# A change to a kernel

A Trainium2 kernel in raw Bass. Each change is traced through the code before it is run; then its result is given, and at the end why.

## The inputs

From the reference program:

~~~python
kernel_name = 'mk_seq_postln_d1_jaxref_r8_88e634'
~~~

The reference program's inputs, by name, type and shape:

~~~text
L0_attn_hidden_states: float32 [4, 512, 256]
L0_attn_Wq: float32 [256, 256]
L0_attn_Wk: float32 [256, 256]
L0_attn_Wv: float32 [256, 256]
L0_attn_Wb: float32 [256, 8]
L0_attn_conv_q: float32 [256, 4]
L0_attn_conv_k: float32 [256, 4]
L0_attn_conv_v: float32 [256, 4]
L0_attn_norm_w: float32 [32]
L0_attn_Wo: float32 [256, 256]
L0_ffn_Wr: float32 [256, 8]
L0_ffn_Wg: float32 [8, 256, 176]
L0_ffn_Wu: float32 [8, 256, 176]
L0_ffn_Wd: float32 [8, 176, 256]
~~~

## The kernel

This version passes the check below. Parts that the changes do not touch are left out, as marked.

~~~python
from contextlib import ExitStack
import concourse.bass as bass
from concourse import mybir
F32 = mybir.dt.float32
F32R = mybir.dt.float32r
I32 = mybir.dt.int32
ALU = mybir.AluOpType
ACT = mybir.ActivationFunctionType
AX = mybir.AxisListType
P = 128
B, T, D = 4, 512, 256
H, DH, TAPS = 8, 32, 4
HG, HL = 2, 4
C = 32
NC = T // C
G = HG * NC
KT = D // P
TT = T // P
E, I, TOP = 8, 176, 2
F = E * I
FT = F // P
BANK = 512
L2_EPS, RMS_EPS, LN_EPS = 1e-6, 1e-5, 1e-5
# ... lines 24 to 30 stand in the diff
    return ap.rearrange("p (g i) -> p g i", i=C)
def along(ap, n):
# ... lines 33 to 39 stand in the diff
        return ctx.enter_context(nc.semaphore(name))
    with ctx:
# ... lines 42 to 46 left out
        wd_hi, wd_lo = (sb(f"wd_{s}", [P, FT, D], F32R) for s in ("hi", "lo"))
# ... lines 48 to 51 left out
        ident = sb("ident", [P, P])
        eye = sb("eye", [P, C])
        causal = sb("causal", [P, C])
        before = sb("before", [P, E, E])
        xT_hi, xT_lo = (sb(f"xT_{s}", [P, KT, T], F32R) for s in ("hi", "lo"))
        y = sb("y", [P, 3, HG * T])
        tok = sb("tok", [P, 3, G * C])
# ... lines 59 to 76 stand in the diff
        h = sb("h", [P, F])
        hT_hi, hT_lo = (sb(f"hT_{s}", [P, 2, 4, P], F32R) for s in ("hi", "lo"))
        stats2, mv2 = sb("stats2", [P, TT, 6]), sb("mv2", [P, TT, 2])
# ... lines 80 to 96 stand in the diff
        of_hi, of_lo = (w[:].rearrange("p k t -> p (k t)") for w in (xT_hi, xT_lo))
        yout = x2
# ... lines 99 to 105 left out
        PIECES = list(pieces())
        slots = [h[:, k * KT * 2 * I:(k + 1) * KT * 2 * I] for k in range(2)]
        def slot(j):
            hi = PIECES[j][0]
            n = hi.shape[1] * hi.shape[2]
# ... lines 111 to 117 stand in the diff
        py = ctx.enter_context(nc.psum_tensor("py", [P, BANK], F32))
        paf = pa[:].rearrange("p r n -> p (r n)")
        pa64 = paf.rearrange("p (g n) -> p g n", n=2 * C)
        names = """ld_x ld_res ld_small ld_w ld_slot0 ld_slot1 st_out
# ... lines 122 to 125 left out
            mm3_done qe_done pu_done mt_done bdM_done qet_done bdQe_done s_done rec_done o_ready
# ... lines 127 to 144 stand in the diff
                sp.dma_start(out[bass.ds(b, 1), :, :].rearrange("o (t p) n -> p (o t) n", p=P), yout[:]).then_inc(s["st_out"], 16)
            load_x(0)
# ... lines 147 to 157 left out
            for j, (hi, lo, src, n) in enumerate(PIECES):
                if j >= 2:
                    sp.wait_ge(s["stage_free"], j - 1)
                if j < E:
                    for half, w in enumerate(src):
# ... lines 163 to 177 stand in the diff
        def _(pe):
            def three(dst, a_hi, a_lo, b_hi, b_lo, first, last):
                pe.matmul(dst, a_hi, b_hi, start=first, stop=False)
                pe.matmul(dst, a_hi, b_lo, start=False, stop=False)
                return pe.matmul(dst, a_lo, b_hi, start=False, stop=last)
# ... lines 183 to 189 stand in the diff
                    last.then_inc(s["xT_ready"], 1)
            def projections(b):
                pe.wait_ge(s["xT_lo_done"], KT * (b + 1))
                for n in range(7):
# ... lines 194 to 196 left out
                    for k in range(KT):
                        if n == 0:
                            a, c = wb_hi[:, k, :], wb_lo[:, k, :]
                        else:
                            j, hg = divmod(n - 1, HG)
                            a, c = (w[:, k, j, hg * P:(hg + 1) * P] for w in (w_hi, w_lo))
# ... lines 203 to 215 stand in the diff
                pe.wait_ge(s["bdT_done"], b + 1)
# ... lines 217 to 220 left out
                pe.wait_ge(s["bdKt_done"], b + 1)
                for r in range(4):
                    pe.wait_ge(s["wu_done"], 4 * b + r + 1)
# ... lines 224 to 230 stand in the diff
                    pe.wait_ge(s["n_done"], 4 * b + r + 1)
# ... lines 232 to 238 stand in the diff
                for c in range(1, NC - 1):
                    pe.wait_ge(s["s_done"], (NC - 1) * b + c)
                    for hg in range(HG):
# ... lines 242 to 247 stand in the diff
                for hg in range(HG):
                    for c in range(NC):
                        last = pe.matmul(pa[:, 2 + hg, c * C:(c + 1) * C], bd2[:, hg * NC + c, :, :].rearrange("p h i -> p (h i)"), S[:, hg, c, :], start=True, stop=True)
                    last.then_inc(s["o_ready"], 1)
            def out_projection(b):
                pe.wait_ge(s["otok_done"], HG * (b + 1))
                pe.wait_ge(s["of_lo_done"], b + 1)
                for t in range(TT):
                    for hg in range(HG):
                        at = hg * T + t * P
                        last = three(pa[:, t, 0:D], of_hi[:, at:at + P], of_lo[:, at:at + P], wo_hi[:, hg, :], wo_lo[:, hg, :], hg == 0, hg == HG - 1)
                    last.then_inc(s["wo_ready"], 1)
            def router(b):
# ... lines 261 to 266 left out
                for t in range(TT):
                    for k in range(KT):
# ... lines 269 to 332 stand in the diff
                for q in range(HL):
                    rows = slice(q * C, q * C + C)
# ... lines 335 to 342 stand in the diff
            def taps_and_silu(b):
                act.wait_ge(s["proj_free"], 7 * b + 1)
                act.activation(blocks_of_beta(th), btr.rearrange("p (c r) -> p r c", r=C)[:, 0:HG, :], ACT.Tanh, scale=0.5).then_inc(s["th_done"], 1)
                for j in range(3):
                    for hg in range(HG):
                        n = HG * j + hg
                        act.wait_ge(s["proj_ready"], 7 * b + n + 2)
                        act.activation(y[:, j, hg * T:(hg + 1) * T], pa[:, (n + 3) % 4, :], ACT.Copy,
                                       scale=taps[:, j, hg, TAPS - 1:TAPS]).then_inc(s["tap_done"], 1)
# ... lines 352 to 357 stand in the diff
            def silu(b, j):
# ... lines 359 to 372 stand in the diff
                    act.wait_ge(s["mm2_done"], 4 * b + r + 1)
                    act.activation(WU[:, 8 * r:8 * r + 8, :], pa64[:, 8 * r:8 * r + 8, :], ACT.Copy).then_inc(s["wu_done"], 1)
                for r in range(4):
                    act.wait_ge(s["m_done"], 4 * b + r + 1)
                    act.activation(Nst[:, 8 * r:8 * r + 8, :], pa64[:, 8 * r:8 * r + 8, C:2 * C], ACT.Copy).then_inc(s["n_done"], 1)
                act.wait_ge(s["mm4_done"], 4 * (b + 1))
                act.wait_ge(s["pm_done"], b + 1)
# ... lines 380 to 386 stand in the diff
                act.wait_ge(s["qet_done"], b + 1)
                spread(bd2, QeT, s["bdQe_done"])
# ... lines 389 to 394 stand in the diff
                if b is not FIRST:
                    act.wait_ge(s["gu_ready"], TT * E * b)
                for k in range(KT):
                    act.wait_ge(s["x2T_ready"], KT * b + k + 1)
# ... lines 399 to 417 stand in the diff
            def high_parts(part):
# ... lines 419 to 440 stand in the diff
                k_rs, q_rs = rs[:, 0:G], rs[:, G:2 * G]
                pool.wait_ge(s["rs_done"], b + 1)
                pool.tensor_tensor(blocks(kn), blocks(tok[:, 0, :]), along(k_rs, C), ALU.mult).then_inc(s["norm_done"], 1)
                pool.wait_ge(s["norm_done"], 4 * b + 1)
                pool.tensor_tensor(R[:, :, 0:C], blocks(kn), along(nbeta[:], C), ALU.mult).then_inc(s["norm_done"], 1)
                pool.tensor_tensor(blocks(qn), blocks(tok[:, 1, :]), along(q_rs, C), ALU.mult).then_inc(s["norm_done"], 1)
                pool.wait_ge(s["tok_done"], 3 * (b + 1))
                pool.tensor_tensor(R[:, :, C:2 * C], blocks(tok[:, 2, :]), along(beta[:], C), ALU.mult).then_inc(s["norm_done"], 1)
            def mask_p(b):
                pool.wait_ge(s["pt_done"], b + 1)
# ... lines 451 to 457 stand in the diff
            def settled(ins):
                own[0] += 1
                ins.then_inc(s["pool_a"], 1)
# ... lines 461 to 468 left out
            pool.affine_select(out=before[:], in_=before[:], compare_op=ALU.is_gt, fill=0.0, base=0, pattern=[[1, E], [-1, E]], channel_multiplier=0).then_inc(s["const_ok"], 1)
            def low_parts(part):
# ... lines 471 to 487 stand in the diff
                def __init__(self, semaphore, per_batch):
                    self.sem, self.per, self.n, self.b = semaphore, per_batch, 0, 0
                def begin(self, b, n=0):
                    self.b, self.n = b, n
                def __call__(self, ins):
                    self.n += 1
                    ins.then_inc(self.sem, 1)
# ... lines 495 to 501 stand in the diff
                o(dve.tensor_scalar(i, i, -1.0, MAGIC, ALU.mult, ALU.add))
# ... lines 503 to 512 left out
            def moments(o, st, m, var):
                o(dve.tensor_tensor(m[:, :, 0], st[:, :, 1], st[:, :, 4], ALU.add))
                o(dve.tensor_tensor(m[:, :, 1], st[:, :, 1], st[:, :, 4], ALU.subtract))
                o(dve.tensor_tensor(var, st[:, :, 2], st[:, :, 5], ALU.add))
                o.wait()
                o(dve.tensor_scalar(var, var, 1.0 / D, LN_EPS, ALU.mult, ALU.add))
                o(dve.scalar_tensor_tensor(m[:, :, 1], m[:, :, 1], 0.25, m[:, :, 1], ALU.mult, ALU.mult))
                o(dve.tensor_scalar(m[:, :, 0], m[:, :, 0], 0.5, None, ALU.mult))
                o.wait()
# ... lines 522 to 528 stand in the diff
            def convolve(b):
                dve.wait_ge(s["proj_ready"], 7 * b + 1)
                dve.transpose(btr, pa[:, 2, :]).then_inc(s["proj_free"], 1)
                for j in range(3):
                    last = [0, 0]
                    for shift in range(1, TAPS):
                        for hg in range(HG):
                            n = HG * j + hg
# ... lines 537 to 580 stand in the diff
                own(dve.tensor_copy(X[:, C::2 * C + 2], A[:, C::2 * C + 2]))
                size = 2
                while size < C:
                    pairs = C // (2 * size)
                    rows = min(size, 8)
# ... lines 586 to 591 stand in the diff
                                at = slice(hi + r0, hi + r0 + rows)
                                if half == 0:
                                    left, right = A3[:, at, lo:hi], X3[:, lo:hi, lo:hi]
                                else:
# ... lines 596 to 601 stand in the diff
                                o3 = Y3(k, size)[:, r0:r0 + rows, :] if half == 0 else X3[:, hi + r0:hi + r0 + rows, lo:hi]
# ... lines 603 to 608 stand in the diff
                    dve.wait_ge(s["mm4_done"], 4 * b + r + 1)
                    gs = slice(8 * r, 8 * r + 8)
# ... lines 611 to 617 stand in the diff
                    dve.tensor_tensor(blocks(Qe)[:, gs, :], pa64[:, gs, 0:C], blocks(qn)[:, gs, :], ALU.add).then_inc(s["qe_done"], 1)
# ... lines 619 to 625 left out
                for c in range(1, NC - 1):
# ... lines 627 to 645 stand in the diff
                dve.wait_ge(s["ld_res"], 16 * (b + 1))
                if b is not FIRST:
# ... lines 648 to 656 left out
                for t in range(TT):
                    if t == TT - 1:
# ... lines 659 to 668 stand in the diff
                    dve.wait_ge(s["x2T_hi_done"], KT * b + k + 1)
                    dve.tensor_tensor(x2T_lo[:, k, :], pa[:, k, :], wide(x2T_hi[:, k, :]), ALU.subtract).then_inc(s["x2T_lo_done"], 1)
# ... lines 671 to 680 left out
                own.wait()
# ... lines 682 to 695 stand in the diff
                own(dve.tensor_reduce(row[:, 1, :], rank[:], AX.X, ALU.add))
                own.wait()
# ... lines 698 to 722 stand in the diff
                    for u in range(TT):
                        ins = dve.tensor_scalar(yout[:, u, :], yout[:, u, :], mv2[:, u, 0:1], rs2[:, u:u + 1], ALU.subtract, ALU.mult)
# ... lines 725 to 751 left out
            dve.tensor_tensor(w_lo[:], stage, wide(w_hi[:]), ALU.subtract)
            dve.tensor_tensor(wr_lo[:], wr_raw[:], wide(wr_hi[:]), ALU.subtract)
# ... lines 754 to 784 stand in the diff
# ... lines 785 to 796 left out
~~~

## The check

Each version is built for the chip and then run in the instruction-level simulator with its race detector on. The run must end, and the outputs must be finite and agree with the reference within bounds. A version can fail by a data race, a semaphore race, a deadlock, NaN or inf, wrong values, a read of memory that it has not written, or a refusal by the build. The simulator fills memory that was never written with NaN and refuses most reads of bytes that still belong to an earlier tile.

## Change 1, to the kernel above

~~~diff
--- before.py
+++ after.py
@@ -24,7 +24,8 @@
 MAGIC = float(0x5F3759DF)
 HT_CHUNKS = [(0, 4), (4, 8), (8, FT)]
 NHT = len(HT_CHUNKS)
-DVE_ATTENTION, DVE_EXPERTS = 145, 25
+STEPS = TT * E + 4
+DVE_PREPARE, DVE_MIX, DVE_EXPERTS = 28, 117, 25
 def wide(ap):
     return ap.bitcast(F32)
 def blocks(ap):
@@ -33,7 +34,7 @@
     return ap.unsqueeze(2).broadcast_to((ap.shape[0], ap.shape[1], n))
 def build(nc, x, wq, wk, wv, wb, cq, ck, cv, norm_w, wo, wr, wg, wu, wd, out):
     ctx = ExitStack()
-    FIRST = 0
+    FIRST, LAST = 0, B - 1
     def sb(name, shape, dt=F32):
         return ctx.enter_context(nc.sbuf_tensor(name, shape, dt))
     def sem(name):
@@ -59,18 +60,19 @@
         big = sb("big", [P, 2 * G * C])
         bd1 = sb("bd1", [P, G, HL, C])
         bd2 = sb("bd2", [P, G, HL, C])
+        zb = sb("zb", [P, G * C])
         R = sb("R", [P, G, 2 * C])
         A = sb("A", [P, C * C])
         X = sb("X", [P, C * C])
-        Y = sb("Y", [P, 256])
         beta, nbeta, th = sb("beta", [P, G]), sb("nbeta", [P, G]), sb("th", [P, G])
         ss, rs, rt = sb("ss", [P, 2 * G]), sb("rs", [P, 2 * G]), sb("rt", [P, 2 * G])
         ri = sb("ri", [P, 2 * G], I32)
+        so, ro, to = sb("so", [P, G]), sb("ro", [P, G]), sb("to", [P, G])
+        io = sb("io", [P, G], I32)
         x2 = sb("x2", [P, TT, D])
         stats, mv = sb("stats", [P, TT, 6]), sb("mv", [P, TT, 2])
         x2T_hi, x2T_lo = (sb(f"x2T_{s}", [P, KT, T], F32R) for s in ("hi", "lo"))
         lg, pr = sb("lg", [P, TT, E]), sb("pr", [P, TT, E])
-        pair, tie = sb("pair", [P, TT, E, E]), sb("tie", [P, TT, E, E])
         rank, cw = sb("rank", [P, TT, E]), sb("cw", [P, TT, E])
         row = sb("row", [P, 4, TT])
         sg = sb("sg", [P, 2, I])
@@ -80,17 +82,19 @@
         va2, rs2, rt2 = sb("va2", [P, TT]), sb("rs2", [P, TT]), sb("rt2", [P, TT])
         ri2 = sb("ri2", [P, TT], I32)
         xin = y[:, 0, :].rearrange("p (t n) -> p t n", t=TT)
-        knf, QeT = y[:, 0, :], y[:, 0, :]
-        pt, otok = y[:, 1, :], y[:, 1, :]
-        TTr, on = y[:, 2, :], y[:, 2, :]
-        kn, Mx, of = tok[:, 0, :], tok[:, 0, :], tok[:, 0, :]
-        qn, Qe = tok[:, 1, :], tok[:, 1, :]
-        Mt = tok[:, 2, :]
-        xres = tok[:, 2, :].rearrange("p (t n) -> p t n", t=TT)
-        btr, sq, prod = big[:, 0:T], big[:], big[:]
+        sq = y[:].rearrange("p j n -> p (j n)")
+        btr = y[:, 2, 0:T]
+        xres = y[:, 2, :].rearrange("p (t n) -> p t n", t=TT)
+        kn, TTr, Mx, QeT = (tok[:, 0, :] for _ in range(4))
+        qn, Qe = (tok[:, 1, :] for _ in range(2))
+        knf, pt = (tok[:, 2, :] for _ in range(2))
+        Mt, otok, of = (zb[:] for _ in range(3))
+        Y = zb[:, 0:256]
+        pair, tie = (zb[:, j * TT * E * E:(j + 1) * TT * E * E].rearrange("p (t e f) -> p t e f", t=TT, e=E) for j in range(2))
         rhs1 = big[:].rearrange("p (g n) -> p g n", n=2 * C)
+        prod = big[:]
         Nst, PU = (big[:, j * G * C:(j + 1) * G * C].rearrange("p (g n) -> p g n", n=C) for j in range(2))
-        sqo = big[:, G * C:2 * G * C]
+        on, sqo = big[:, 0:G * C], big[:, G * C:2 * G * C]
         x1 = big[:, 0:TT * D].rearrange("p (t n) -> p t n", t=TT)
         WU = R
         S = A[:].rearrange("p (r c n) -> p r c n", r=HG, c=NC)
@@ -111,7 +115,16 @@
             return slots[j % 2][:, 0:n].rearrange("p (t n) -> p t n", t=hi.shape[1])
         def loaded(j):
             return 16 * sum(2 if i < E else 1 for i in range(j % 2, j + 1, 2))
-        BETWEEN = [range(0, 4), range(4, 8), range(8, 11), range(11, 14)]
+        BETWEEN = [range(0, 2), range(2, 6), range(6, 10), range(10, 14)]
+        def earlier(b, k):
+            return not isinstance(b, int) or b >= k
+        TRANSPOSE_AT = {4: (0, 0), 7: (0, 1), 1: (1, 2)}
+        DOWN_AT = {5: (0, 0), 0: (1, 1), 2: (1, 2)}
+        def due(table, n):
+            t, e = divmod(n, E)
+            if e in table and 0 <= t - table[e][0] < TT:
+                return t - table[e][0], table[e][1]
+            return None
         pa = ctx.enter_context(nc.psum_tensor("pa", [P, 4, BANK], F32))
         pg = [ctx.enter_context(nc.psum_tensor(f"pg{i}", [P, BANK], F32)) for i in range(2)]
         ph = ctx.enter_context(nc.psum_tensor("ph", [P, BANK], F32))
@@ -127,18 +140,25 @@
             otok_done sqo_done ro_done on_done of_done of_hi_done of_lo_done wo_ready x1_done pm_done down_done x2_done
             x2T_ready x2T_hi_done x2T_lo_done lg_ready lm_done exp_done cw_done
             gu_ready silu2_done h_done hT_ready hT_hi_done hT_lo_done y1_done out_ok
-            dve_a dve_m pool_a""".split()
+            dve_p dve_a dve_m pool_a""".split()
         s = {n: sem(n) for n in names}
+        def steps(step, first, last):
+            if step:
+                for n in range(first, last):
+                    step(n)
         block = ctx.enter_context(nc.Block())
         stage_loads = E + 1
         @block.sync
         def _(sp):
             def load_x(b):
                 if b is not FIRST:
-                    sp.wait_ge(s["bdQe_done"], b)
+                    sp.wait_ge(s["rs_done"], b)
                 sp.dma_start(xin[:], x[bass.ds(b, 1), :, :].rearrange("o (t p) n -> p (o t) n", p=P)).then_inc(s["ld_x"], 16)
             def load_res(b):
-                sp.wait_ge(s["bdM_done"], b + 1)
+                if b is not LAST:
+                    sp.wait_ge(s["tok_done"], 3 * (b + 2))
+                else:
+                    sp.wait_ge(s["x1_done"], b)
                 sp.dma_start(xres[:], x[bass.ds(b, 1), :, :].rearrange("o (t p) n -> p (o t) n", p=P)).then_inc(s["ld_res"], 16)
             def store(b):
                 sp.wait_ge(s["out_ok"], (b + 1))
@@ -163,15 +183,17 @@
                         sp.dma_start(slot(j)[:, :, half * I:(half + 1) * I], w.rearrange("(t p) n -> p t n", p=P)).then_inc(s[f"ld_slot{j % 2}"], 16)
                 else:
                     sp.dma_start(slot(j), src.rearrange("(t p) n -> p t n", p=P)).then_inc(s[f"ld_slot{j % 2}"], 16)
-                if j == BETWEEN[2][-1]:
-                    load_res(0)
-            load_x(1)
-            with sp.Fori(1, B - 1) as b:
+                if j == 1:
+                    load_x(1)
+            load_res(0)
+            load_x(2)
+            with sp.Fori(1, B - 2) as b:
+                load_res(b)
+                load_x(b + 2)
                 store(b - 1)
+            for b in range(B - 2, B):
                 load_res(b)
-                load_x(b + 1)
-            store(B - 2)
-            load_res(B - 1)
+                store(b - 1)
             store(B - 1)
             sp.wait_ge(s["st_out"], 16 * B)
         @block.tensor
@@ -183,7 +205,9 @@
             def x_transposes(b):
                 pe.wait_ge(s["ld_x"], 16 * (b + 1))
                 if b is not FIRST:
-                    pe.wait_ge(s["cw_done"], b)
+                    pe.wait_ge(s["proj_free"], 7 * b)
+                if earlier(b, 2):
+                    pe.wait_ge(s["cw_done"], b - 1)
                 for k in range(KT):
                     for t in range(TT):
                         last = pe.transpose(pa[:, k, t * P:(t + 1) * P], xin[:, t, k * P:(k + 1) * P], ident[:])
@@ -203,13 +227,16 @@
                         last = three(dst, a, c, xT_hi[:, k, :], xT_lo[:, k, :], k == 0, k == KT - 1)
                     last.then_inc(s["proj_ready"], 1)
             def gram(b):
-                pe.wait_ge(s["proj_free"], 7 * (b + 1))
+                if b is not LAST:
+                    pe.wait_ge(s["proj_free"], 7 * (b + 2))
+                else:
+                    pe.wait_ge(s["cw_done"], b)
                 pe.wait_ge(s["rhs1_done"], b + 1)
                 pe.wait_ge(s["bdK_done"], b + 1)
                 for g in range(G):
                     last = pe.matmul(pa64[:, g, :], bd1[:, g, :, :].rearrange("p h i -> p (h i)"), rhs1[:, g, :], start=True, stop=True)
                 last.then_inc(s["mm1_done"], 1)
-            def solve(b, between):
+            def solve(b):
                 pe.wait_ge(s["norm_done"], 4 * (b + 1))
                 pe.wait_ge(s["A_done"], b + 1)
                 pe.wait_ge(s["pt_done"], b + 1)
@@ -224,7 +251,6 @@
                     for g in range(8 * r, 8 * r + 8):
                         last = pe.matmul(pa64[:, g, :], bd2[:, g, :, :].rearrange("p h i -> p (h i)"), WU[:, g, :], start=True, stop=True)
                     last.then_inc(s["mm4_done"], 1)
-                between()
                 pe.wait_ge(s["bdP_done"], b + 1)
                 for r in range(4):
                     pe.wait_ge(s["m_done"], 4 * b + r + 1)
@@ -232,7 +258,7 @@
                     for g in range(8 * r, 8 * r + 8):
                         last = pe.matmul(pa64[:, g, :], bd2[:, g, :, :].rearrange("p h i -> p (h i)"), WU[:, g, :], start=True, stop=True)
                     last.then_inc(s["mm3_done"], 1)
-            def recurrence(b):
+            def recurrence(b, step):
                 pe.wait_ge(s["qe_done"], 4 * (b + 1))
                 pe.wait_ge(s["pu_done"], 4 * (b + 1))
                 pe.wait_ge(s["bdM_done"], b + 1)
@@ -242,6 +268,7 @@
                         at = (c % 2) * HG * C + hg * C
                         last = pe.matmul(pa[:, 0, at:at + C], bd1[:, hg * NC + c, :, :].rearrange("p h i -> p (h i)"), S[:, hg, c, :], start=True, stop=True)
                     last.then_inc(s["rec_done"], 1)
+                    step(c)
             def outputs(b):
                 pe.wait_ge(s["bdQe_done"], b + 1)
                 pe.wait_ge(s["s_done"], (NC - 1) * (b + 1))
@@ -269,64 +296,60 @@
                         a, c = (w[:, k, t * P:(t + 1) * P] for w in (x2T_hi, x2T_lo))
                         last = three(pa[:, 2, t * E:(t + 1) * E], a, c, wr_hi[:, k, :], wr_lo[:, k, :], k == 0, k == KT - 1)
                 last.then_inc(s["lg_ready"], 1)
-            def experts(m, t):
-                for e in range(E):
-                    n = t * E + e
+            def transposes(m, t, j):
+                f0, f1 = HT_CHUNKS[j]
+                if t or j:
+                    pe.wait_ge(s["hT_lo_done"], NHT * (TT * m + t) + j)
+                pe.wait_ge(s["h_done"], TT * E * m + t * E + (f1 * P - 1) // I + 1)
+                for f in range(f0, f1):
+                    last = pe.transpose(ph[:, (f - f0) * P:(f - f0 + 1) * P], h[:, f * P:(f + 1) * P], ident[:])
+                last.then_inc(s["hT_ready"], 1)
+            def down(m, t, j):
+                if j == 0 and t:
+                    pe.wait_ge(s["y1_done"], TT * m + t)
+                pe.wait_ge(s["hT_lo_done"], NHT * (TT * m + t) + j + 1)
+                at = (NHT * t + j) % 2
+                f0, f1 = HT_CHUNKS[j]
+                for f in range(f0, f1):
+                    last = three(py[:, 0:D], hT_hi[:, at, f - f0, :], hT_lo[:, at, f - f0, :], wd_hi[:, f, :], wd_lo[:, f, :], f == 0, f == FT - 1)
+                last.then_inc(s["down_done"], 1)
+            def experts(m, n):
+                t, e = divmod(n, E)
+                if t < TT:
                     if n >= 2:
                         pe.wait_ge(s["h_done"], TT * E * m + n - 1)
                     for k in range(KT):
                         a, c = (w[:, k, t * P:(t + 1) * P] for w in (x2T_hi, x2T_lo))
                         last = three(pg[e % 2][:, 0:2 * I], a, c, gu_hi[:, k, e, :], gu_lo[:, k, e, :], k == 0, k == KT - 1)
                     last.then_inc(s["gu_ready"], 1)
-                pe.wait_ge(s["h_done"], TT * E * m + (t + 1) * E)
-                before_chunks = NHT * (TT * m + t)
-                def transposes(j):
-                    f0, f1 = HT_CHUNKS[j]
-                    if t or j:
-                        pe.wait_ge(s["hT_lo_done"], before_chunks + j)
-                    for f in range(f0, f1):
-                        last = pe.transpose(ph[:, (f - f0) * P:(f - f0 + 1) * P], h[:, f * P:(f + 1) * P], ident[:])
-                    last.then_inc(s["hT_ready"], 1)
-                def down(j):
-                    pe.wait_ge(s["hT_lo_done"], before_chunks + j + 1)
-                    at = (NHT * t + j) % 2
-                    f0, f1 = HT_CHUNKS[j]
-                    for f in range(f0, f1):
-                        last = three(py[:, 0:D], hT_hi[:, at, f - f0, :], hT_lo[:, at, f - f0, :], wd_hi[:, f, :], wd_lo[:, f, :], f == 0, f == FT - 1)
-                    last.then_inc(s["down_done"], 1)
-                transposes(0)
-                transposes(1)
-                if t:
-                    pe.wait_ge(s["y1_done"], TT * m + t)
-                down(0)
-                transposes(2)
-                down(1)
-                down(2)
+                if due(TRANSPOSE_AT, n):
+                    transposes(m, *due(TRANSPOSE_AT, n))
+                if due(DOWN_AT, n):
+                    down(m, *due(DOWN_AT, n))
+            def body(b, prepares, step):
+                if prepares:
+                    x_transposes(b + 1)
+                    projections(b + 1)
+                steps(step, 0, 2)
+                gram(b)
+                steps(step, 2, 18)
+                solve(b)
+                recurrence(b, lambda c: steps(step, 17 + c, 18 + c) if c < 11 else None)
+                outputs(b)
+                steps(step, 28, STEPS)
+                out_projection(b)
+                router(b)
             pe.wait_ge(s["const_ok"], 1)
             pe.wait_ge(s["split_ok"], 1)
             x_transposes(0)
             projections(0)
-            gram(0)
-            solve(0, lambda: None)
-            recurrence(0)
-            outputs(0)
-            out_projection(0)
+            body(0, True, None)
             pe.wait_ge(s["split_ok"], 2)
-            router(0)
-            with pe.Fori(1, B) as b:
-                x_transposes(b)
-                projections(b)
-                experts(b - 1, 0)
-                gram(b)
-                experts(b - 1, 1)
-                experts(b - 1, 2)
-                solve(b, lambda: experts(b - 1, 3))
-                recurrence(b)
-                outputs(b)
-                out_projection(b)
-                router(b)
-            for t in range(TT):
-                experts(B - 1, t)
+            with pe.Fori(1, B - 1) as b:
+                body(b, True, lambda n: experts(b - 1, n))
+            body(B - 1, False, lambda n: experts(B - 2, n))
+            for n in range(STEPS):
+                experts(B - 1, n)
         @block.scalar
         def _(act):
             def spread(dst, src, done):
@@ -335,8 +358,8 @@
                     last = act.activation(dst[rows, :, q, :], blocks(src[rows]), ACT.Copy)
                 last.then_inc(done, 1)
             def x_split(b):
-                if b is not FIRST:
-                    act.wait_ge(s["wo_ready"], TT * b)
+                if earlier(b, 2):
+                    act.wait_ge(s["wo_ready"], TT * (b - 1))
                 for k in range(KT):
                     act.wait_ge(s["xT_ready"], KT * b + k + 1)
                     act.activation(xT_hi[:, k, :], pa[:, k, :], ACT.Copy).then_inc(s["xT_hi_done"], 1)
@@ -352,6 +375,7 @@
                     if j:
                         silu(b, j - 1)
                 silu(b, 2)
+            def squares(b):
                 for j in range(2):
                     act.wait_ge(s["tok_done"], 3 * b + j + 1)
                     act.activation(sq[:, j * 1024:(j + 1) * 1024], tok[:, j, :], ACT.Square).then_inc(s["sq_done"], 1)
@@ -359,14 +383,15 @@
                 act.wait_ge(s["proj_free"], 7 * b + 1 + HG * (j + 1))
                 act.activation(y[:, j, :], y[:, j, :], ACT.Silu).then_inc(s["silu_done"], 1)
             def spread_k(b):
+                act.wait_ge(s["knf_done"], b + 1)
+                spread(bd1, knf, s["bdK_done"])
+            def spread_k_tokens(b):
                 act.wait_ge(s["norm_done"], 4 * b + 1)
                 spread(bd2, kn, s["bdKt_done"])
-                act.wait_ge(s["knf_done"], b + 1)
-                spread(bd1, knf, s["bdK_done"])
             def take_p(b):
                 act.wait_ge(s["A_done"], b + 1)
                 act.activation(blocks(pt), pa64[:, :, C:2 * C], ACT.Copy).then_inc(s["pt_done"], 1)
-            def take_solved(b, between):
+            def take_solved(b):
                 act.wait_ge(s["TT_done"], b + 1)
                 spread(bd1, TTr, s["bdT_done"])
                 for r in range(4):
@@ -380,7 +405,6 @@
                 spread(bd2, pt, s["bdP_done"])
                 act.wait_ge(s["mt_done"], b + 1)
                 spread(bd1, Mt, s["bdM_done"])
-                between(3)
                 for r in range(4):
                     act.wait_ge(s["qe_done"], 4 * b + r + 1)
                     act.activation(PU[:, 8 * r:8 * r + 8, :], pa64[:, 8 * r:8 * r + 8, C:2 * C], ACT.Copy).then_inc(s["pu_done"], 1)
@@ -389,6 +413,7 @@
             def normalise_o(b):
                 act.wait_ge(s["otok_done"], HG * (b + 1))
                 act.activation(sqo, otok, ACT.Square).then_inc(s["sqo_done"], 1)
+            def take_of(b):
                 act.wait_ge(s["of_done"], b + 1)
                 act.activation(of_hi, of, ACT.Copy).then_inc(s["of_hi_done"], 1)
             def x2_split(b):
@@ -399,19 +424,21 @@
                     act.activation(x2T_hi[:, k, :], pa[:, k, :], ACT.Copy).then_inc(s["x2T_hi_done"], 1)
                 act.wait_ge(s["lm_done"], b + 1)
                 act.activation(pr[:], lg[:], ACT.Exp).then_inc(s["exp_done"], 1)
-            def experts(m, t):
-                for e in range(E):
-                    n = t * E + e
+            def experts(m, n):
+                t, e = divmod(n, E)
+                if t < TT:
                     if n >= 2:
                         act.wait_ge(s["h_done"], TT * E * m + n - 1)
                     act.wait_ge(s["gu_ready"], TT * E * m + n + 1)
                     act.activation(sg[:, e % 2, :], pg[e % 2][:, 0:I], ACT.Silu).then_inc(s["silu2_done"], 1)
-                for j, (f0, f1) in enumerate(HT_CHUNKS):
-                    n = NHT * t + j
-                    if n >= 2:
-                        act.wait_ge(s["down_done"], NHT * TT * m + n - 1)
-                    act.wait_ge(s["hT_ready"], NHT * TT * m + n + 1)
-                    act.activation(hT_hi[:, n % 2, 0:f1 - f0, :], ph[:, 0:(f1 - f0) * P].rearrange("p (f n) -> p f n", n=P), ACT.Copy).then_inc(s["hT_hi_done"], 1)
+                if due(TRANSPOSE_AT, n):
+                    t, j = due(TRANSPOSE_AT, n)
+                    f0, f1 = HT_CHUNKS[j]
+                    k = NHT * t + j
+                    if k >= 2:
+                        act.wait_ge(s["down_done"], NHT * TT * m + k - 1)
+                    act.wait_ge(s["hT_ready"], NHT * TT * m + k + 1)
+                    act.activation(hT_hi[:, k % 2, 0:f1 - f0, :], ph[:, 0:(f1 - f0) * P].rearrange("p (f n) -> p f n", n=P), ACT.Copy).then_inc(s["hT_hi_done"], 1)
             def blocks_of_beta(ap):
                 return ap[:].rearrange("p (r c) -> p r c", r=HG)
             act.wait_ge(s["zero_ok"], 1)
@@ -419,22 +446,39 @@
                 for j in BETWEEN[part]:
                     act.wait_ge(s[f"ld_slot{j % 2}"], loaded(j))
                     act.activation(PIECES[j][0], slot(j), ACT.Copy).then_inc(s["mul_done"], 1)
-            def attention(b, between):
-                x_split(b)
-                taps_and_silu(b)
-                between(0)
+            def body(b, prepares, step):
+                if prepares:
+                    x_split(b + 1)
                 spread_k(b)
+                if prepares:
+                    taps_and_silu(b + 1)
+                spread_k_tokens(b)
+                steps(step, 0, 2)
                 take_p(b)
-                between(1)
-                between(2)
-                take_solved(b, between)
+                steps(step, 2, 18)
+                if step is None:
+                    high_parts(1)
+                    high_parts(2)
+                take_solved(b)
+                steps(step, 18, 28)
+                if prepares:
+                    squares(b + 1)
+                if step is None:
+                    high_parts(3)
                 normalise_o(b)
+                steps(step, 28, STEPS)
+                take_of(b)
                 x2_split(b)
-            attention(0, high_parts)
-            with act.Fori(1, B) as b:
-                attention(b, lambda t: experts(b - 1, t))
-            for t in range(TT):
-                experts(B - 1, t)
+            x_split(0)
+            taps_and_silu(0)
+            squares(0)
+            high_parts(0)
+            body(0, True, None)
+            with act.Fori(1, B - 1) as b:
+                body(b, True, lambda n: experts(b - 1, n))
+            body(B - 1, False, lambda n: experts(B - 2, n))
+            for n in range(STEPS):
+                experts(B - 1, n)
         @block.gpsimd
         def _(pool):
             def normalise(b):
@@ -451,7 +495,7 @@
                 pool.tensor_tensor(blocks(pt), blocks(pt), causal[:].unsqueeze(1).broadcast_to((P, G, C)), ALU.mult).then_inc(s["pm_done"], 1)
             def normalise_o(b):
                 pool.wait_ge(s["ro_done"], b + 1)
-                pool.tensor_tensor(blocks(on), blocks(otok), along(rs[:, 0:G], C), ALU.mult).then_inc(s["on_done"], 1)
+                pool.tensor_tensor(blocks(on), blocks(otok), along(ro[:], C), ALU.mult).then_inc(s["on_done"], 1)
                 pool.wait_ge(s["of_hi_done"], b + 1)
                 pool.tensor_tensor(of_lo, of, wide(of_hi), ALU.subtract).then_inc(s["of_lo_done"], 1)
             own = [0]
@@ -471,17 +515,21 @@
                 for j in BETWEEN[part]:
                     pool.wait_ge(s["mul_done"], j + 1)
                     pool.tensor_tensor(PIECES[j][1], slot(j), wide(PIECES[j][0]), ALU.subtract).then_inc(s["stage_free"], 1)
+            def body(b, prepares, first=False):
+                mask_p(b)
+                if first:
+                    low_parts(1)
+                    low_parts(2)
+                    low_parts(3)
+                normalise_o(b)
+                if prepares:
+                    normalise(b + 1)
             normalise(0)
             low_parts(0)
-            mask_p(0)
-            low_parts(1)
-            low_parts(2)
-            low_parts(3)
-            normalise_o(0)
-            with pool.Fori(1, B) as b:
-                normalise(b)
-                mask_p(b)
-                normalise_o(b)
+            body(0, True, True)
+            with pool.Fori(1, B - 1) as b:
+                body(b, True)
+            body(B - 1, False)
         @block.vector
         def _(dve):
             class Own:
@@ -495,7 +543,7 @@
                     return self.n
                 def wait(self, k=None):
                     dve.wait_ge(self.sem, self.per * self.b + (self.n if k is None else k))
-            own, own_m = Own(s["dve_a"], DVE_ATTENTION), Own(s["dve_m"], DVE_EXPERTS)
+            own_p, own, own_m = Own(s["dve_p"], DVE_PREPARE), Own(s["dve_a"], DVE_MIX), Own(s["dve_m"], DVE_EXPERTS)
             def rsqrt(o, a, i, t, r, done=None, scale=None):
                 o(dve.tensor_scalar(i, a.bitcast(I32), 1, None, ALU.logical_shift_right))
                 o.wait()
@@ -522,7 +570,7 @@
                 o(dve.tensor_tensor(var, var, m[:, :, 1], ALU.add))
                 o.wait()
             def x_split(b):
-                own.begin(b)
+                own_p.begin(b)
                 for k in range(KT):
                     dve.wait_ge(s["xT_hi_done"], KT * b + k + 1)
                     dve.tensor_tensor(xT_lo[:, k, :], pa[:, k, :], wide(xT_hi[:, k, :]), ALU.subtract).then_inc(s["xT_lo_done"], 1)
@@ -537,44 +585,47 @@
                             if shift == 1:
                                 dve.wait_ge(s["tap_done"], 6 * b + n + 1)
                             else:
-                                own.wait(last[hg])
+                                own_p.wait(last[hg])
                             at = y[:, j, hg * T + shift:(hg + 1) * T]
                             ins = dve.scalar_tensor_tensor(at, pa[:, (n + 3) % 4, 0:T - shift], taps[:, j, hg, TAPS - 1 - shift:TAPS - shift], at, ALU.mult, ALU.add)
                             if shift == TAPS - 1:
                                 ins.then_inc(s["proj_free"], 1)
                             else:
-                                last[hg] = own(ins)
+                                last[hg] = own_p(ins)
                     if j == 0:
                         dve.wait_ge(s["th_done"], b + 1)
-                        own(dve.tensor_scalar(beta[:], th[:], 0.5, 0.5, ALU.mult, ALU.add))
-                        own(dve.tensor_scalar(nbeta[:], th[:], -0.5, -0.5, ALU.mult, ALU.add))
-                    if j:
-                        to_tokens(b, j - 1)
-                to_tokens(b, 2)
+                        own_p(dve.tensor_scalar(beta[:], th[:], 0.5, 0.5, ALU.mult, ALU.add))
+                        own_p(dve.tensor_scalar(nbeta[:], th[:], -0.5, -0.5, ALU.mult, ALU.add))
+            def norms(b):
+                if earlier(b, 1):
+                    dve.wait_ge(s["bdQe_done"], b)
+                for j in range(3):
+                    to_tokens(b, j)
                 for j in range(2):
                     dve.wait_ge(s["sq_done"], 2 * b + j + 1)
-                    k = own(dve.tensor_reduce(ss[:, j * G:(j + 1) * G], blocks(sq[:, j * 1024:(j + 1) * 1024]), AX.X, ALU.add))
-                own.wait()
-                own(dve.tensor_scalar(ss[:], ss[:], L2_EPS, None, ALU.add))
-                own.wait()
-                rsqrt(own, ss[:], ri[:], rt[:], rs[:])
+                    k = own_p(dve.tensor_reduce(ss[:, j * G:(j + 1) * G], blocks(sq[:, j * 1024:(j + 1) * 1024]), AX.X, ALU.add))
+                own_p.wait()
+                own_p(dve.tensor_scalar(ss[:], ss[:], L2_EPS, None, ALU.add))
+                own_p.wait()
+                rsqrt(own_p, ss[:], ri[:], rt[:], rs[:])
                 dve.tensor_scalar(rs[:, G:2 * G], rs[:, G:2 * G], float(DH) ** -0.5, None, ALU.mult).then_inc(s["rs_done"], 1)
+                assert own_p.n == DVE_PREPARE, own_p.n
             def to_tokens(b, j):
                 dve.wait_ge(s["silu_done"], 3 * b + j + 1)
                 dve.transpose(tok[:, j, :], y[:, j, :]).then_inc(s["tok_done"], 1)
+            def k_to_channels(b):
+                own.begin(b)
+                dve.wait_ge(s["norm_done"], 4 * (b + 1))
+                dve.transpose(knf, kn).then_inc(s["knf_done"], 1)
             def to_channels(b):
-                dve.wait_ge(s["norm_done"], 4 * b + 1)
-                dve.transpose(knf, kn).then_inc(s["knf_done"], 1)
-                dve.wait_ge(s["norm_done"], 4 * b + 2)
                 own(dve.transpose(rhs1[:, :, 0:C], R[:, :, 0:C]))
-                dve.wait_ge(s["norm_done"], 4 * b + 3)
                 dve.transpose(rhs1[:, :, C:2 * C], blocks(qn)).then_inc(s["rhs1_done"], 1)
             A3, X3 = (m[:].rearrange("p (i j) -> p i j", j=C) for m in (A, X))
             def cube(at, rows, size):
                 return prod[:, at:at + rows * size * size].rearrange("p (i c j) -> p i c j", c=size, j=size)
             def Y3(k, size):
                 return Y[:, k * size * size:(k + 1) * size * size].rearrange("p (i j) -> p i j", j=size)
-            def invert(b):
+            def invert(b, step):
                 dve.wait_ge(s["mm1_done"], b + 1)
                 dve.transpose(A[:].rearrange("p (i j) -> p i j", j=C), pa64[:, :, 0:C].rearrange("p g i -> p i g")).then_inc(s["A_done"], 1)
                 dve.wait_ge(s["A_done"], b + 1)
@@ -586,6 +637,7 @@
                     each = rows * size * size
                     for half in range(2):
                         for r0 in range(0, size, rows):
+                            step()
                             own.wait()
                             for k in range(pairs):
                                 lo, hi = 2 * k * size, (2 * k + 1) * size
@@ -596,6 +648,7 @@
                                     left, right = X3[:, at, hi:hi + size], Y3(k, size)
                                 k4 = (P, rows, size, size)
                                 own(dve.tensor_tensor(cube(k * each, rows, size), left.unsqueeze(2).broadcast_to(k4), right.rearrange("p j c -> p c j").unsqueeze(1).broadcast_to(k4), ALU.mult))
+                            step()
                             own.wait()
                             for k in range(pairs):
                                 lo, hi = 2 * k * size, (2 * k + 1) * size
@@ -603,6 +656,7 @@
                                 own(dve.tensor_reduce(o3, cube(k * each, rows, size), AX.X, ALU.add))
                     size *= 2
                 own.wait()
+                dve.wait_ge(s["bdKt_done"], b + 1)
                 dve.transpose(blocks(TTr).rearrange("p g i -> p i g"), X3[:]).then_inc(s["TT_done"], 1)
             def take_m(b):
                 for r in range(4):
@@ -611,7 +665,7 @@
                     dve.tensor_tensor(blocks(Mx)[:, gs, :], pa64[:, gs, 0:C], eye[:].unsqueeze(1).broadcast_to((P, 8, C)), ALU.add).then_inc(s["m_done"], 1)
                 dve.wait_ge(s["m_done"], 4 * (b + 1))
                 dve.transpose(Mt, Mx).then_inc(s["mt_done"], 1)
-            def recurrence(b):
+            def recurrence(b, step):
                 for r in range(4):
                     dve.wait_ge(s["mm3_done"], 4 * b + r + 1)
                     gs = slice(8 * r, 8 * r + 8)
@@ -627,19 +681,22 @@
                     dve.wait_ge(s["rec_done"], (NC - 2) * b + c)
                     at = (c % 2) * HG * C
                     dve.tensor_tensor(S[:, :, c + 1, :], pa[:, 0, at:at + HG * C].rearrange("p (r n) -> p r n", r=HG), N4[:, :, c, :], ALU.add).then_inc(s["s_done"], 1)
-            def attention_out(b):
+                    step(c)
+            def take_output(b):
                 for hg in range(HG):
                     dve.wait_ge(s["o_ready"], HG * b + hg + 1)
                     dve.wait_ge(s["pu_done"], 4 * (b + 1))
                     gs = slice(hg * NC, (hg + 1) * NC)
                     dve.tensor_tensor(blocks(otok)[:, gs, :], pa[:, 2 + hg, :].rearrange("p (c n) -> p c n", n=C), PU[:, gs, :], ALU.add).then_inc(s["otok_done"], 1)
+            def normalise_o(b):
                 dve.wait_ge(s["sqo_done"], b + 1)
-                own(dve.tensor_reduce(ss[:, 0:G], blocks(sqo), AX.X, ALU.add))
-                own.wait()
-                own(dve.tensor_scalar(ss[:, 0:G], ss[:, 0:G], 1.0 / DH, RMS_EPS, ALU.mult, ALU.add))
-                own.wait()
-                rsqrt(own, ss[:, 0:G], ri[:, 0:G], rt[:, 0:G], rs[:, 0:G])
-                dve.tensor_copy(rt[:, 0:1], ss[:, 0:1]).then_inc(s["ro_done"], 1)
+                own(dve.tensor_reduce(so[:, 0:G], blocks(sqo), AX.X, ALU.add))
+                own.wait()
+                own(dve.tensor_scalar(so[:, 0:G], so[:, 0:G], 1.0 / DH, RMS_EPS, ALU.mult, ALU.add))
+                own.wait()
+                rsqrt(own, so[:, 0:G], io[:, 0:G], to[:, 0:G], ro[:, 0:G])
+                dve.tensor_copy(to[:, 0:1], so[:, 0:1]).then_inc(s["ro_done"], 1)
+            def o_to_channels(b):
                 dve.wait_ge(s["on_done"], b + 1)
                 dve.transpose(of, on).then_inc(s["of_done"], 1)
             def layer_norm(b):
@@ -659,10 +716,10 @@
                         dve.wait_ge(s["x1_done"], b + 1)
                     own(dve.bn_stats(stats[:, t, :], x1[:, t, :]))
                 own.wait()
-                moments(own, stats, mv, ss[:, 0:TT])
-                rsqrt(own, ss[:, 0:TT], ri[:, 0:TT], rt[:, 0:TT], rs[:, 0:TT])
+                moments(own, stats, mv, so[:, 0:TT])
+                rsqrt(own, so[:, 0:TT], io[:, 0:TT], to[:, 0:TT], ro[:, 0:TT])
                 for t in range(TT):
-                    ins = dve.tensor_scalar(x2[:, t, :], x1[:, t, :], mv[:, t, 0:1], rs[:, t:t + 1], ALU.subtract, ALU.mult)
+                    ins = dve.tensor_scalar(x2[:, t, :], x1[:, t, :], mv[:, t, 0:1], ro[:, t:t + 1], ALU.subtract, ALU.mult)
                 ins.then_inc(s["x2_done"], 1)
             def route(b):
                 for k in range(KT):
@@ -682,14 +739,14 @@
                 own(dve.tensor_tensor(pr[:], pr[:], row[:, 2, :].unsqueeze(2).broadcast_to(k3), ALU.mult))
                 own.wait()
                 mine, other = pr[:].unsqueeze(3).broadcast_to(k4), pr[:].unsqueeze(2).broadcast_to(k4)
-                own(dve.tensor_tensor(pair[:], other, mine, ALU.is_gt))
-                own(dve.tensor_tensor(tie[:], other, mine, ALU.is_equal))
-                own.wait()
-                own(dve.tensor_tensor(tie[:], tie[:], before[:].unsqueeze(1).broadcast_to(k4), ALU.mult))
-                own.wait()
-                own(dve.tensor_tensor(pair[:], pair[:], tie[:], ALU.add))
-                own.wait()
-                own(dve.tensor_reduce(rank[:], pair[:], AX.X, ALU.add))
+                own(dve.tensor_tensor(pair, other, mine, ALU.is_gt))
+                own(dve.tensor_tensor(tie, other, mine, ALU.is_equal))
+                own.wait()
+                own(dve.tensor_tensor(tie, tie, before[:].unsqueeze(1).broadcast_to(k4), ALU.mult))
+                own.wait()
+                own(dve.tensor_tensor(pair, pair, tie, ALU.add))
+                own.wait()
+                own(dve.tensor_reduce(rank[:], pair, AX.X, ALU.add))
                 own.wait()
                 own(dve.scalar_tensor_tensor(rank[:], rank[:], TOP - 0.5, pr[:], ALU.is_lt, ALU.mult))
                 own.wait()
@@ -698,25 +755,30 @@
                 own(dve.reciprocal(row[:, 2, :], row[:, 1, :]))
                 own.wait()
                 dve.tensor_tensor(cw[:], rank[:], row[:, 2, :].unsqueeze(2).broadcast_to(k3), ALU.mult).then_inc(s["cw_done"], 1)
-                assert own.n == DVE_ATTENTION, own.n
-            def experts(m, t):
-                if t == 0:
+                assert own.n == DVE_MIX, own.n
+            def experts(m, n):
+                t, e = divmod(n, E)
+                if n == 0:
                     own_m.begin(m)
                     dve.wait_ge(s["cw_done"], m + 1)
-                else:
-                    dve.wait_ge(s["hT_ready"], NHT * (TT * m + t))
-                for e in range(E):
-                    dve.wait_ge(s["silu2_done"], TT * E * m + t * E + e + 1)
+                if t < TT:
+                    if t:
+                        dve.wait_ge(s["hT_ready"], NHT * (TT * m + t - 1) + min(((e + 1) * I - 1) // (4 * P) + 1, NHT))
+                    dve.wait_ge(s["silu2_done"], TT * E * m + n + 1)
                     dve.scalar_tensor_tensor(h[:, e * I:(e + 1) * I], pg[e % 2][:, I:2 * I], cw[:, t, e:e + 1], sg[:, e % 2, :], ALU.mult, ALU.mult).then_inc(s["h_done"], 1)
-                for j, (f0, f1) in enumerate(HT_CHUNKS):
-                    dve.wait_ge(s["hT_hi_done"], NHT * (TT * m + t) + j + 1)
-                    at = (NHT * t + j) % 2
-                    dve.tensor_tensor(hT_lo[:, at, 0:f1 - f0, :], ph[:, 0:(f1 - f0) * P].rearrange("p (f n) -> p f n", n=P), wide(hT_hi[:, at, 0:f1 - f0, :]), ALU.subtract).then_inc(s["hT_lo_done"], 1)
-                dve.wait_ge(s["down_done"], NHT * (TT * m + t + 1))
-                dve.tensor_tensor(yout[:, t, :], py[:, 0:D], x2[:, t, :], ALU.add).then_inc(s["y1_done"], 1)
-                dve.wait_ge(s["y1_done"], TT * m + t + 1)
-                own_m(dve.bn_stats(stats2[:, t, :], yout[:, t, :]))
-                if t == TT - 1:
+                if due(TRANSPOSE_AT, n):
+                    t, j = due(TRANSPOSE_AT, n)
+                    f0, f1 = HT_CHUNKS[j]
+                    k = NHT * t + j
+                    dve.wait_ge(s["hT_hi_done"], NHT * TT * m + k + 1)
+                    dve.tensor_tensor(hT_lo[:, k % 2, 0:f1 - f0, :], ph[:, 0:(f1 - f0) * P].rearrange("p (f n) -> p f n", n=P), wide(hT_hi[:, k % 2, 0:f1 - f0, :]), ALU.subtract).then_inc(s["hT_lo_done"], 1)
+                if n % E == 3 and n > E:
+                    t = n // E - 1
+                    dve.wait_ge(s["down_done"], NHT * (TT * m + t + 1))
+                    dve.tensor_tensor(yout[:, t, :], py[:, 0:D], x2[:, t, :], ALU.add).then_inc(s["y1_done"], 1)
+                    dve.wait_ge(s["y1_done"], TT * m + t + 1)
+                    own_m(dve.bn_stats(stats2[:, t, :], yout[:, t, :]))
+                if n == STEPS - 1:
                     own_m.wait()
                     moments(own_m, stats2, mv2, va2[:])
                     rsqrt(own_m, va2[:], ri2[:], rt2[:], rs2[:])
@@ -754,31 +816,46 @@
             dve.tensor_tensor(wo_lo[:], stage_o, wide(wo_hi[:]), ALU.subtract)
             dve.tensor_tensor(wb_lo[:], wb_wide[:], wide(wb_hi[:]), ALU.subtract).then_inc(s["split_ok"], 1)
             dve.wait_ge(s["split_ok"], 1)
-            def attention(b, between):
-                x_split(b)
-                convolve(b)
-                between(0)
+            def body(b, prepares, step):
+                k_to_channels(b)
+                if prepares:
+                    x_split(b + 1)
                 to_channels(b)
-                invert(b)
-                between(1)
-                between(2)
+                if prepares:
+                    convolve(b + 1)
+                steps(step, 0, 2)
+                place = iter(range(2, 18))
+                def within_inversion():
+                    n = next(place, None)
+                    if step and n is not None:
+                        step(n)
+                invert(b, within_inversion)
+                for n in place:
+                    steps(step, n, n + 1)
                 take_m(b)
-                between(3)
-                recurrence(b)
-                attention_out(b)
+                recurrence(b, lambda c: steps(step, 17 + c, 18 + c) if c < 11 else None)
+                if prepares:
+                    norms(b + 1)
+                take_output(b)
+                normalise_o(b)
+                steps(step, 28, STEPS)
+                o_to_channels(b)
+                if step is None:
+                    dve.wait_ge(s["stage_free"], len(PIECES))
+                    dve.tensor_copy(rs2[:, 0:1], va2[:, 0:1]).then_inc(s["split_ok"], 1)
                 layer_norm(b)
                 route(b)
-            def nothing(t):
-                if t == 3:
-                    dve.wait_ge(s["stage_free"], E + 1)
-                    dve.tensor_copy(rs2[:, 0:1], va2[:, 0:1]).then_inc(s["split_ok"], 1)
             dve.memset(va2[:], 0.0).then_inc(k0, 1)
             dve.wait_ge(k0, 4)
-            attention(0, nothing)
-            with dve.Fori(1, B) as b:
-                attention(b, lambda t: experts(b - 1, t))
-            for t in range(TT):
-                experts(B - 1, t)
+            x_split(0)
+            convolve(0)
+            norms(0)
+            body(0, True, None)
+            with dve.Fori(1, B - 1) as b:
+                body(b, True, lambda n: experts(b - 1, n))
+            body(B - 1, False, lambda n: experts(B - 2, n))
+            for n in range(STEPS):
+                experts(B - 1, n)
 NAMES = ["hidden_states", "Wq", "Wk", "Wv", "Wb", "conv_q", "conv_k", "conv_v", "norm_w", "Wo"]
 _INS = [f"L0_attn_{n}" for n in NAMES] + [f"L0_ffn_{n}" for n in ("Wr", "Wg", "Wu", "Wd")]
 def kernel(**inputs):
~~~

### Trace

1. Hunks in order.
 - Constants: STEPS=36, and 145 is split into 28+117.
 - LAST is added.
 - Buffers: zb, so, ro, to and io are new; Y, pair and tie become views of zb; xres, btr and sq move into y; kn, TTr, Mx, QeT, knf and pt move within tok; `on` moves into big.
 - BETWEEN and the TRANSPOSE_AT/DOWN_AT tables.
 - A semaphore dve_p.
 - Sync: load_x runs a batch ahead, load_res has new waits.
 - PE, ACT, Pool and DVE: batch b+1 is prepared inside body(b), and experts of b-1 run in 36 steps.

2. Sync order, B=4. Does it deadlock? `load_x(1)` after piece 1 waits rs_done 1, from norms(0), which precedes body(0). `load_res(0)` waits tok_done 6 and `load_x(2)` waits rs_done 2; norms(1) in body(0) gives both. The loop runs b=1 only: tok_done 9, rs_done 3, out_ok 1, all from body(1) before layer_norm(1). Then load_res(2) (tok 12), store(1), load_res(3) (x1_done 3), store(2), store(3). store(1) does not stand behind load_res(3), so layer_norm(2) can proceed. Every batch is loaded and stored once.

3. y. Plane 0 takes x(b) after rs_done b; the reduce of sq(b-1) precedes rs on DVE, guarded by own_p.wait. Plane 2 holds btr, v, then xres. load_res(b) follows tok_done 3(b+2), the transposes of batch b+1. btr(b+2) in body(b+1) follows layer_norm(b) on DVE, which has waited on ld_res. The last case uses x1_done 3. Is the tanh read of btr lost to taps of j=2? No: before the taps of j=2 ACT waits in `silu(b, 0)` for proj_free 7b+3, which DVE posts after its wait for tap_done of j=0, and ACT posts that after the tanh; the DVE write was awaited by proj_free 7b+1.

4. tok. Can norms(b+1) overwrite QeT, Qe or pt too soon? `dve.wait_ge(s["bdQe_done"], b)`, called with b+1, demands the QeT spread of batch b; the pt spread is earlier on ACT. Qe was transposed on DVE before. knf replaces v only after norm_done 4(b+1), whose fourth increment is the Pool read of tok 2. TTr replaces kn after `bdKt_done, b + 1`. The in-place kn write waits on rs_done, after the sq reads.

5. zb and big. Y(b) follows route(b-1), hence all readers of `of`. Mt is spread before bdM_done, so before rec and o_ready; otok then replaces it. `of` follows on_done, and sqo_done came earlier. pair/tie follow the projection of this batch. Widths: Y needs at most 16·16=256; pair and tie take 256 each, inside 1024. `on` occupies the Nst half, which the recurrence has finished; sqo replaces PU after both otok_done. x1 follows the transpose of `on` on DVE.

6. xT and pa. x_split(b+1) waits wo_ready 4b, so of_hi/of_lo of b-1 have been read. take_of(b) follows of_done(b), after convolve(b+1) and therefore proj_ready 7(b+2). x_transposes(b+1) waits proj_free 7(b+1) and, from batch 2, cw_done b, so the router and out-projection banks of b-1 are drained. gram(b) waits proj_free 7(b+2), or cw_done 3 in the last batch. Experts touch only pg, ph, py.

7. Step tables. Tile t: chunks at 8t+4, 8t+7, 8t+9; downs at 8t+5, 8t+8, 8t+10; y1 at 8t+11. For t=3: 28, 31, 33; 29, 32, 34; 35. Chunk needs: 511//176+1=3, 1023//176+1=6, 8 increments of h_done, all produced by earlier DVE steps. h reuse: e=0 waits chunk 1 of the previous tile, e=2 (columns 352 to 527) two chunks, e=5 three (posted at 8t+1). hT slot k waits down_done k-1, that is down k-2: k=2 at step 9 needs down 0 from step 5; k=3 at 12 needs down 1 from 8. py is guarded by y1_done at 8t+3 against the down at 8t+5.

8. Do the engines interleave without a cycle? PE does steps 0–1, gram, 2–17, solve. DVE does 0–1, then A, and 2–17 inside invert: sizes 2, 4, 8, 16 give 2+2+2+4 iterations, 20 calls for 16 steps. ACT does 0–1, take_p (only A_done), 2–17, take_solved. Steps 18–27 sit in the recurrence at c=1..10 on PE and DVE; ACT runs them after take_solved, whose inputs precede the c loop. norms then meets squares, after ACT step 27. Steps 28–35 follow take_output and the sqo of ACT on all three. No cycle appears.

9. Batch 0. Pieces: 8 plus six for wd, 14 in all, matching BETWEEN. Pool runs low_parts 1–3 after mask_p, fed by ACT after take_p and squares(1). DVE waits stage_free 14 before split_ok 2, and PE takes that before the first expert; h, the staging area, is not written by experts before. The router comes before that wait, but wr_lo is written before split_ok 1.

10. Counts. own_p: 12 conv + 2 beta + 2 reduces + 1 + rsqrt = 28 if rsqrt issues 11. Its two printed starting instructions plus three rounds of three would give 11; the rounds are left out. The sum remains 145.

11. Space. Growth is 4096+512−3072=1536 bytes. The large buffers: gu 45056, wd 22528, w 12288, wo 4096, xT 8192, y and tok 24576, big 8192, bd 32768, zb 4096, R 8192, A and X 8192, x2 4096, x2T 8192, h 5632, hT 8192: 204288. Small printed ones add about 5 KiB, the left-out wb and taps perhaps 2 KiB more. The Trainium skill gives about 208 KiB usable, 212992 bytes. The gu, wo and wb shapes are inferred from use, so the total cannot be closed; it is tight but not shown to exceed.

12. Own semaphores and statistics. so/ro/to/io separate the output norm from rs, which norms(b+1) now fills before normalise_o(b). Without that, Pool's normalise(b+1) would meet overwritten rs. Pool reads ro before on_done, and layer_norm rewrites it later.

13. Weighing. No printed line shows a race or a cycle. The riskiest new access is norms(b+1) overwriting tok during batch b, closed by the bdQe_done wait. The remaining risk is SBUF space at build. The forecast is a pass.

Verdict before the run: it passes the check (chance of passing: 74 in 100).

### Result

The version passed the check.

## Why change 1 passed

A near version failed with a data race:

~~~text
RaceCondition: Single-core race (core 0)
WRITE(y) without proper synchronization with prior op WRITE(y) that updates ld_res to 48, but this WRITE only waited on ld_res >= 32. Both are SDMA packets (numbered per (queue, engine) ring, over the whole run, in the order their producers registered them): prior is packets on HWDGE queue of SP (qSPDynamicHW) engines 0,1,2,3,4,5,6,7,8,9,10,11,12,13,14,15 (#42 on engine 0); current is packets on HWDGE queue of SP (qSPDynamicHW) engines 0,1,2,3,4,5,6,7,8,9,10,11,12,13,14,15 (#44 on engine 0): same ring (engine 0), but no packet from #42 up to (not including) #44 carries DMB or WB, and a bit on  [cut]
[cut]
~~~

From that version to this one:

~~~diff
--- before.py
+++ after.py
@@ -158,4 +158,6 @@
                 if b is not LAST:
                     sp.wait_ge(s["tok_done"], 3 * (b + 2))
+                else:
+                    sp.wait_ge(s["x1_done"], b)
                 sp.dma_start(xres[:], x[bass.ds(b, 1), :, :].rearrange("o (t p) n -> p (o t) n", p=P)).then_inc(s["ld_res"], 16)
             def store(b):
~~~

The delicate place is the reload of `xres`, now plane 2 of `y`. Every `load_res` writes it, and the writes of two DMAs from one queue are not ordered by that queue: the Trainium skill's DMA page says only a wait on the completion semaphore orders them, and the message applies the same rule.

For `b` below `LAST`, `sp.wait_ge(s["tok_done"], 3 * (b + 2))` carries that order. The transposes of batch `b + 1` come after `layer_norm(b - 1)` on DVE, which had passed `dve.wait_ge(s["ld_res"], 16 * (b + 1))` for its own batch.

Batch 3 has no next batch to prepare, so this wait cannot exist there. Without the `else`, the last wait before `load_res(3)` is that of `store(1)`; the `tok_done` 12 that `load_res(2)` waited for also lies before `layer_norm(2)`. That store waits `out_ok` 2, reached by batch 1's experts inside `body(2)`, before `layer_norm(2)`. So only `ld_res` 32, awaited in `layer_norm(1)`, is known. The near run says exactly this: prior write to 48, current waited on 32, both on SP's queue. The pair is `load_res(2)` and `load_res(3)`.

`sp.wait_ge(s["x1_done"], b)` with `b` = 3 means `layer_norm(2)` has waited for 48 and added `xres`, so both the earlier write and its read are over. The lines that raise `x1_done` are left out.

The trace in hindsight. The forecast was right. Step 3 came nearest: it notes "The last case uses x1_done 3" and step 2 walks the sync order correctly, but neither asks whether `load_res(3)` can overtake `load_res(2)`, the write pair of the near run. Step 13 names the overwriting of tok as the riskiest access instead.

One detail of step 1 is false: `kn` and `Mx` stay in plane 0 of `tok`, and `TTr`, `QeT`, `knf` and `pt` come into `tok` from `y`, so they do not move within it. Step 8 is loose where it lets steps 28 to 35 follow `take_output` and the sqo of ACT on all three engines: on PE they follow only `outputs(b)`. Neither changes the forecast.

Step 10 rests on left-out rounds of `rsqrt`, step 9 on an unprinted count of six wd pieces, and step 11 on inferred shapes. The result settles these for the build: the kernel fits, and the asserts on `DVE_PREPARE` and `DVE_MIX` hold. What a chip does is not run.

To carry over. When loads are moved a batch ahead and a wait is tied to the next batch, check the last batch separately: its DMA into a reused buffer still needs a wait that implies the previous DMA into it has completed and been read.
